# A change to a kernel

A Trainium2 kernel in raw Bass. Each change is traced through the code before it is run; then its result is given, and at the end why.

## The inputs

From the reference program:

~~~python
kernel_name = 'mk_prb_d1_jaxref_r8_70d9e1'
~~~

The reference program's inputs, by name, type and shape:

~~~text
L0_attn_hidden_states: float32 [1, 2048, 256]
L0_attn_Wq: float32 [256, 256]
L0_attn_bq: float32 [256]
L0_attn_Wk: float32 [256, 256]
L0_attn_bk: float32 [256]
L0_attn_Wv: float32 [256, 256]
L0_attn_bv: float32 [256]
L0_attn_Wo: float32 [256, 256]
L0_attn_bo: float32 [256]
L0_ffn_router_w: float32 [8, 256]
L0_ffn_gate_w: float32 [8, 176, 256]
L0_ffn_up_w: float32 [8, 176, 256]
L0_ffn_down_w: float32 [8, 256, 176]
~~~

## The kernel

This version passes the check below. Parts that the changes do not touch are left out, as marked.

~~~python
from contextlib import ExitStack
import concourse.bass as bass
from concourse import mybir
ALU = mybir.AluOpType
ACT = mybir.ActivationFunctionType
AX = mybir.AxisListType
F32 = mybir.dt.float32
BF16 = mybir.dt.bfloat16
I32 = mybir.dt.int32
U32 = mybir.dt.uint32
P = 128
S, HID, HEADS = 2048, 256, 16
DH = HID // HEADS
NT = S // P
HC = HID // P
START = -(-S // 10)
RECENT = S // 4
NK = START + RECENT
E, I = 8, 176
IH = I // 2
EPS = 1e-5
SCALE = DH ** -0.5
NSLOT = NT + E - 1
QB = 512
NQB = S // QB
CHUNKS = [(0, P, 0), (P, START - P, 1)] + [
    (START + P * j, P, (S - RECENT) // P + j) for j in range(RECENT // P)]
NCH = len(CHUNKS)
KR = 6 * DH
KM = KR + 2
UNITS = NCH * NQB
RING = 3
VW = 32
LOADS = 12 * 16
ORDER = 2 * ("SMSSMSMP" + "SMSSMSMP" + "SMSSMSP")
assert (ORDER.count("S"), ORDER.count("M"), ORDER.count("P")) == (UNITS, NT, NCH)
ROUNDS = (HEADS - 4) // RING
XR = 4
XB = 6
XROUNDS = (NSLOT - 1 - XB) // XR
XE = XB + XR * XROUNDS
C_ID, C_TRI, C_ONE, C_CNT = 0, P, 2 * P, 3 * P
C_REV = C_CNT + NT
C_SLOT = C_REV + E
C_END = C_SLOT + NSLOT
def layer(nc, x_d, wqk_d, wv_d, wo_d, bqk_d, bvo_d, rt_d, gu_d, dn_d, tab_d, const_d,
          q_dram, k_dram, o_dram, sum_dram, recip_dram, xs_dram, y_dram, out_d):
    with ExitStack() as ctx:
        def sb(name, shape, dt=F32):
            return ctx.enter_context(nc.sbuf_tensor(name, shape, dt))
        def sem(name):
            return ctx.enter_context(nc.semaphore(name))
        x_sb = sb("x_sb", [P, NT, HID])
        xn = sb("xn", [P, NT, HID])
        y_tok = xn
        xnT = sb("xnT", [P, HC, S])
        attnT = xnT
# ... lines 58 to 65 left out
        gu = sb("gu", [P, E * HC * 2 * I])
        dn = sb("dn", [IH, E * 2 * HID])
        probs = sb("probs", [P, RING, S])
        rot = probs[:, :, :].rearrange("p r (a n) -> p r a n", a=4)
        recips = tab
        q_op = [sb(f"q_op{n}", [KM, S], BF16) for n in range(RING)]
        k_op = [sb(f"k_op{n}", [KM, NK], BF16) for n in range(RING)]
        v_all = sb("v_all", [P, HEADS * NCH * VW])
        v_op = [sb(f"v_op{n}", [P, NCH * VW]) for n in range(RING)]
# ... lines 75 to 83 left out
        rstd = sb("rstd", [P, NT])
        mx = sb("mx", [P, RING, NT])
        neg = sb("neg", [P, RING, 2 * NT], BF16)
        neg_row = sb("neg_row", [2 * NT, RING, P], BF16)
# ... lines 88 to 100 left out
        row_of = sb("row_of", [P, NT], U32)
        ys = [sb(f"ys{n}", [P, HID]) for n in range(XR)]
        temps = probs[:, :, :].rearrange("p r n -> p (r n)")
        xsT, th, ga, hid, hidT = [], [], [], [], []
        at = 0
        for n in range(2):
            for group, rows, size in ((xsT, P, HC * P), (th, P, I), (ga, P, I), (hid, P, I), (hidT, IH, 2 * P)):
                group.append(temps[0:rows, at:at + size])
                at += size
        logits_T = o_st[0]
        xs = [o_st[n // 2][:, HID * (n % 2):HID * (n % 2) + HID] for n in range(XR)]
        prob = [probs[:, 0, :], dn[:, 0:S], probs[:, 1, :], probs[:, 2, :],
                wqk[:].rearrange("p w n -> p (w n)"), gu[:, 0:S]]
        ps = ctx.enter_context(nc.psum_tensor("ps", [P, 8 * 512], F32))
        def bank(n):
            return ps[:, 512 * n:512 * n + 512]
        turned_neg = ps[0:2 * NT, 2048 - P // 2:2048].bitcast(BF16)
        ident, tri, ones = (const[:, c:c + P] for c in (C_ID, C_TRI, C_ONE))
        x_in = [sem(f"x_in{g}") for g in range(4)]
        const_in, wqk_in, tab_in = sem("const_in"), sem("wqk_in"), sem("tab_in")
# ... lines 121 to 132 left out
        parts_stored = [sem(f"parts_stored{n}") for n in range(2)]
# ... lines 134 to 140 left out
        xs_turned, xsT_ready, gu_done, tanh_done, half_done, hid_done = (
            sem(n) for n in ("xs_turned", "xsT_ready", "gu_done", "tanh_done", "half_done", "hid_done"))
        hid_turned, hidT_ready, down_done, ys_ready = (
            sem(n) for n in ("hid_turned", "hidT_ready", "down_done", "ys_ready"))
        gathered = sem("gathered")
        qk_loaded, v_loaded = sem("qk_loaded"), sem("v_loaded")
        max_scored, max_reduced = sem("max_scored"), sem("max_reduced")
# ... lines 148 to 156 left out
        PROJ = [(0, 0, START, 0)] + [(1, QB * b, QB, QB * b) for b in range(NQB)] + [
            (0, S - RECENT, RECENT, START)]
        NPROJ = len(PROJ)
        PBANKS = [(0, 1), (2, 3), (5, 6)]
        VBANKS = (4, 7)
        LOW_ON_POOL = (2, 3, 4)
        V_AFTER = {2: (0, 1), 4: (2, 3), 5: (4, 5)}
        V_READ_AT = {3: (0, 1), 4: (2, 3), 5: (4, 5)}
        RANK_AT = 1
        def wait_lowest(engine, u):
            if u in LOW_ON_POOL:
                engine.wait_ge(lo_on_pool, LOW_ON_POOL.index(u) + 1)
            else:
                engine.wait_ge(lo_ready, u + 1 - len([n for n in LOW_ON_POOL if n < u]))
        def form_lowest(engine, u):
            n, r = PROJ[u][2], u % RING
            engine.wait_ge(mid_ready, u + 1)
            engine.tensor_tensor(parts[:, u % 2, 2, :, 0:n], rot[:, r, 1:4:2, 0:n], parts[:, u % 2, 1, :, 0:n],
                                 ALU.subtract).then_inc(lo_on_pool if u in LOW_ON_POOL else lo_ready, 1)
        block = ctx.enter_context(nc.Block())
        @block.sync
        def _(sp):
# ... lines 179 to 190 left out
            def store_part(u, part):
                is_q, t0, n, c0 = PROJ[u]
                if part < 2:
                    sp.wait_ge((hi_ready, mid_ready)[part], u + 1)
                else:
                    wait_lowest(sp, u)
                dst = (q_dram if is_q else k_dram)[part, :, c0:c0 + n].rearrange("(p two) n -> p two n", two=2)
                sp.dma_start(dst, parts[:, u % 2, part, :, 0:n]).then_inc(parts_stored[u % 2], 16)
            sp.wait_ge(zero_filled, 16)
            sp.dma_start(gu[:], gu_d).then_inc(expert_w_in, 16)
            sp.dma_start(dn[:], dn_d).then_inc(expert_w_in, 16)
            sp.dma_start(wo[:], wo_d).then_inc(wo_in, 16)
            for u in range(NPROJ):
                for part in range(3):
                    store_part(u, part)
            def load_head(h, slot):
                for term, part in enumerate((0, 0, 0, 1, 1, 2)):
                    sp.dma_start(q_op[slot][DH * term:DH * term + DH, :],
                                 q_dram[part, bass.ds(h * DH, DH), :]).then_inc(qk_loaded, 16)
                for term, part in enumerate((0, 1, 2, 0, 1, 0)):
                    sp.dma_start(k_op[slot][DH * term:DH * term + DH, :],
                                 k_dram[part, bass.ds(h * DH, DH), :]).then_inc(qk_loaded, 16)
            def load_xs(t, slot):
                sp.dma_start(xs[slot], xs_dram[bass.ds(t * P, P), :]).then_inc(xs_in[slot], 16)
            def store_ys(t, slot):
                sp.wait_ge(ys_ready, t + 1)
                sp.dma_start(y_dram[bass.ds(t * P, P), :], ys[slot][:]).then_inc(ys_stored[slot], 16)
            def expert_step(t, slot, load=True, store=True):
                if load:
                    sp.wait_ge(xs_turned, t + 1)
                    load_xs(t + XR, slot)
                if store:
                    store_ys(t - 2, (slot - 2) % XR)
            for t in range(XR):
                expert_step(t, t, store=t >= 2)
            for n in range(2):
                sp.wait_ge(parts_stored[n], 48 * len(range(n, NPROJ, 2)))
            load_head(0, 0)
            with sp.Fori(1, (NSLOT - XR) // XR) as i:
                for j in range(XR):
                    expert_step(i * XR + j, j)
            load_head(1, 1)
            for t in range((NSLOT - XR) // XR * XR, NSLOT + 2):
                expert_step(t, t % XR, load=t + XR < NSLOT)
            def load_neg(h, slot):
                sp.wait_ge(neg_copied, h + 1)
                sp.dma_start(q_op[slot][KR:KM, :].rearrange("s (t p) -> s t p", p=P),
                             neg_row[:, slot, :]).then_inc(neg_loaded, 16)
            def store_o(h, slot):
                sp.wait_ge(o_copied, h + 1)
                sp.dma_start(sum_dram[bass.ds(h, 1), :].rearrange("a (b n) -> (a b) n", b=NQB),
                             o_st[slot][DH:P:VW, :]).then_inc(sum_stored, 16)
                for b in range(NQB):
                    sp.dma_start(o_dram[bass.ds(h * DH, DH), QB * b:QB * b + QB],
                                 o_st[slot][VW * b:VW * b + DH, :]).then_inc(o_stored, 16)
                sp.wait_ge(sum_stored, (h + 1) * 16)
                sp.dma_start(sum_c[:, slot, :], sum_dram[bass.ds(h, 1), :].rearrange("a (p f) -> (a p) f", p=P)
                             ).then_inc(sum_in, 16)
            def store_recip(h, slot):
                sp.wait_ge(recip_done, h + 1)
                sp.dma_start(recip_dram[bass.ds(h, 1), :].rearrange("a (p f) -> (a p) f", p=P),
                             recip_c[:, slot, :]).then_inc(recip_stored, 16)
            def head_step(h, k, first=False, load=True, turn=True):
                if load:
                    if not first:
                        sp.wait_ge(scored, h * UNITS)
                    load_head(h + 2, (k + 2) % RING)
                if not first:
                    store_o(h - 1, (k - 1) % RING)
                if turn:
                    load_neg(h + 1, (k + 1) % RING)
                if not first:
                    store_recip(h - 1, (k - 1) % RING)
            def load_attn(h0, h1, done):
                m, p0, p1 = h0 * DH // P, h0 * DH % P, (h1 - 1) * DH % P + DH
                sp.wait_ge(o_stored, 16 * NQB * h1)
                sp.dma_start(attnT[p0:p1, m, :], o_dram[h0 * DH:h1 * DH, :]).then_inc(done, 16)
                sp.wait_ge(recip_stored, 16 * h1)
                for h in range(h0, h1):
                    sp.dma_start(recips[h * DH % P:h * DH % P + DH, m, :],
                                 recip_dram[h:h + 1, :].broadcast_to([DH, S])).then_inc(done, 16)
            load_neg(0, 0)
            head_step(0, 0, first=True)
            head_step(1, 1)
            with sp.Fori(0, ROUNDS) as i:
                for j in range(RING):
                    head_step(i * RING + 2 + j, (2 + j) % RING)
            head_step(14, 2, load=False)
            load_attn(0, HEADS // 2, attn_in[0])
            head_step(15, 0, load=False, turn=False)
            load_attn(HEADS // 2, HEADS - 1, attn_in[1])
            store_o(15, 0)
# ... lines 283 to 291 left out
        def _(pool):
# ... lines 293 to 298 left out
            for n in range(RING):
                pool.memset(k_op[n][KR:KM, :], 1.0).then_inc(ones_ready, 1)
                pool.wait_ge(ones_ready, n + 1)
            pool.memset(v_all[:], 1.0).then_inc(ones_ready, 1)
# ... lines 303 to 310 left out
            for t in range(XR):
                pool.dma_start(xs[t], xs_dram[P * t:P * t + P, :]).then_inc(xs_first, 16)
            for u in LOW_ON_POOL[1:]:
                form_lowest(pool, u)
            def copy_v(h, slot):
                pool.tensor_copy(v_op[slot][:], v_all[:, bass.ds(h * (NCH * VW), NCH * VW)]
                                 ).then_inc(v_loaded, 1)
            pool.wait_ge(v_read, NCH)
            for h in range(RING):
                copy_v(h, h)
            for n in range(XR):
                pool.wait_ge(ys_stored[n], 16 * len(range(n, NSLOT, XR)))
            for t in range(NT):
                pool.indirect_dma_start(
                    out=y_tok[:, t, :], out_offset=None, in_=y_dram,
                    in_offset=bass.IndirectOffsetOnAxis(ap=row_of[:, t:t + 1], axis=0)
                ).then_inc(gathered, 16)
            pool.wait_ge(wv_in, 32)
# ... lines 329 to 338 left out
        def _(pe):
            pe.wait_ge(const_in, 16)
            for pair in range(NT // 2):
# ... lines 342 to 345 left out
                for m in range(HC):
                    for j in range(2):
                        ins = pe.transpose(bank(b)[:, 256 * m + P * j:256 * m + P * j + P],
                                           xn[:, 2 * pair + j, P * m:P * m + P], ident)
                ins.then_inc(xT_in_psum, 1)
            pe.wait_ge(rt_in, 16)
            for b in range(NQB):
                pe.wait_ge(xnT_ready, 2 * b + 2)
                for m in range(HC):
                    ins = pe.matmul(bank(4)[VW * b:VW * b + VW, :], rt[:, VW * m:VW * m + VW],
                                    xnT[:, m, QB * b:QB * b + QB], start=m == 0, stop=m == HC - 1)
            ins.then_inc(logits_T_ready, 1)
            pe.wait_ge(logits_T_copied, 1)
            for j in range(QB // P):
                ins = pe.transpose(bank(7)[:, P * j:P * j + P], logits_T[:, P * j:P * j + P], ident)
            ins.then_inc(logits_ready, 1)
            def project_v(c):
                c0, rows, tile = CHUNKS[c]
                if c == 0:
                    pe.wait_ge(wv_in, 32)
                if c == 1:
                    pe.wait_ge(rank_read, 1)
                if c >= 2:
                    pe.wait_ge(v_read, c - 1)
                for m in range(HC):
                    ins = pe.matmul(bank(VBANKS[c % 2])[0:rows, 0:HID], xnT[:, m, P * tile:P * tile + rows],
                                    wv[:, HID * m:HID * m + HID], start=m == 0, stop=m == HC - 1)
                ins.then_inc(v_in_psum, 1)
            pe.wait_ge(wqk_in, 32)
            for u, (is_q, t0, n, c0) in enumerate(PROJ):
                if u == RANK_AT:
                    pe.wait_ge(hot_ready, 1)
                    hot = te["hot"][:].rearrange("p t e -> p (t e)")
                    pe.matmul(bank(7)[:, 0:NT * E], tri, hot, start=True, stop=True)
                    pe.matmul(bank(7)[:, NT * E:2 * NT * E], ones, hot, start=True,
                              stop=True).then_inc(rank_ready, 1)
                if u >= RING:
                    pe.wait_ge(proj_read, 4 * (u - RING + 1))
                for odd in range(2):
                    for m in range(HC):
                        ins = pe.matmul(bank(PBANKS[u % RING][odd])[:, 0:n],
                                        wqk[:, is_q, HID * m + P * odd:HID * m + P * odd + P],
                                        xnT[:, m, t0:t0 + n], start=m == 0, stop=m == HC - 1)
                ins.then_inc(proj_ready, 1)
                for c in V_AFTER.get(u, ()):
                    project_v(c)
            def turn_rows(t, b, slot, rnd, static_first=False):
                if isinstance(t, int) and t < XR:
                    pe.wait_ge(xs_first, 16 * XR)
                else:
                    pe.wait_ge(xs_in[slot], rnd * 16)
                if not static_first:
                    pe.wait_ge(xsT_ready, t - 1)
                for m in range(HC):
                    ins = pe.transpose(bank(2 + b)[:, P * m:P * m + P], xs[slot][:, P * m:P * m + P], ident)
                ins.then_inc(xs_turned, 1)
            def gate_up(t, b, free=True):
                e = pe.value_load(expert[0:1, bass.ds(t, 1)], min_val=0, max_val=E - 1)
                pe.wait_ge(xsT_ready, t + 1)
                if free:
                    pe.wait_ge(hid_done, t - 1)
                for m in range(HC):
                    ins = pe.matmul(bank(b)[:, 0:2 * I], xsT[b][:, P * m:P * m + P],
                                    gu[:, bass.ds(e * (HC * 2 * I) + 2 * I * m, 2 * I)],
                                    start=m == 0, stop=m == HC - 1)
                ins.then_inc(gu_done, 1)
            def down(t, b, free=True):
                e = pe.value_load(expert[0:1, bass.ds(t, 1)], min_val=0, max_val=E - 1)
                pe.wait_ge(hidT_ready, t + 1)
                if free:
                    pe.wait_ge(ys_ready, t - 1)
                for m in range(2):
                    ins = pe.matmul(bank(6 + b)[:, 0:HID], hidT[b][:, P * m:P * m + P],
                                    dn[:, bass.ds(e * (2 * HID) + HID * m, HID)],
                                    start=m == 0, stop=m == 1)
                ins.then_inc(down_done, 1)
            def turn_hidden(t, b, free=True):
                pe.wait_ge(hid_done, t + 1)
                if free:
                    pe.wait_ge(hidT_ready, t - 1)
                for m in range(2):
                    ins = pe.transpose(bank(4 + b)[0:IH, P * m:P * m + P], hid[b][:, IH * m:IH * m + IH], ident)
                ins.then_inc(hid_turned, 1)
            def expert_step(s, j, rnd):
                static = isinstance(s, int)
                if not static or s < NSLOT:
                    gate_up(s, j % 2, not static or s >= 2)
                if not static or s + 1 < NSLOT:
                    turn_rows(s + 1, (j + 1) % 2, (j + 1) % XR, rnd, static and s + 1 < 2)
                if not static or s >= 2:
                    down(s - 2, j % 2, not static or s >= 4)
                if not static or 1 <= s <= NSLOT:
                    turn_hidden(s - 1, (j + 1) % 2, not static or s >= 3)
            pe.wait_ge(proj_read, 4 * NPROJ)
            pe.wait_ge(v_read, NCH)
            pe.wait_ge(expert_w_in, 32)
            turn_rows(0, 0, 0, 0, True)
            for s in range(XB):
                expert_step(s, s % XR, (s + 1) // XR)
            with pe.Fori(0, XROUNDS) as i:
                for j in range(XB, XB + XR):
                    expert_step(i * XR + j, j % XR, i + (j + 1) // XR)
            for s in range(XE, NSLOT + 2):
                expert_step(s, s % XR, (s + 1) // XR)
            def max_tile(h, t, slot, head0=False):
                if not head0 or t >= 2:
                    pe.wait_ge(max_reduced, h * NT + t - 1)
                if t == 3 and not head0:
                    pe.wait_ge(neg_copied, h)
                if t == 1 and not head0:
                    turn_neg(h - 1, (slot - 1) % RING)
                at = 1024 * (t % 2)
                for c0, n in ((0, 512), (512, NK - 512)):
                    ins = pe.matmul(ps[:, at + c0:at + c0 + n], q_op[slot][0:KR, P * t:P * t + P],
                                    k_op[slot][0:KR, c0:c0 + n], start=True, stop=True)
                ins.then_inc(max_scored, 1)
            def turn_neg(h, slot):
                pe.wait_ge(neg_ready, h + 1)
                pe.transpose(turned_neg, neg[:, slot, :], id16[:]).then_inc(neg_turned, 1)
            def pv(h, c, slot, head0=False):
                rows = CHUNKS[c][1]
                pe.wait_ge(exp_done, h * UNITS + NQB * (c + 1))
                if c == 0:
                    pe.wait_ge(v_loaded, h + 1)
                    if not head0:
                        pe.wait_ge(o_copied, h)
                for b in range(NQB):
                    ins = pe.matmul(bank(7)[VW * b:VW * b + VW, :], v_op[slot][0:rows, VW * c:VW * c + VW],
                                    prob[c][0:rows, QB * b:QB * b + QB],
                                    start=c == 0, stop=c == NCH - 1)
                ins.then_inc(pv_done, 1)
            def head_step(h, k, first=False, rest_of_next=True, start_after=True):
                u = j = p = 0
                for what in ORDER:
                    if what == "S":
                        c, b = divmod(u, NQB)
                        c0, rows, _ = CHUNKS[c]
                        if not (first and u < RING):
                            pe.wait_ge(exp_done, h * UNITS + u - (RING - 1))
                        if u == 0:
                            pe.wait_ge(neg_loaded, (h + 1) * 16)
                        pe.matmul(bank(4 + u % RING)[0:rows, :], k_op[k][:, c0:c0 + rows],
                                  q_op[k][:, QB * b:QB * b + QB], start=True, stop=True).then_inc(scored, 1)
                        u += 1
                    elif what == "M":
                        if j < NT // 2 and rest_of_next:
                            max_tile(h + 1, NT // 2 + j, (k + 1) % RING)
                        if j >= NT // 2 and start_after:
                            if j == NT // 2:
                                pe.wait_ge(qk_loaded, (h + 3) * LOADS)
                            max_tile(h + 2, j - NT // 2, (k + 2) % RING)
                        if j == NT // 2 + 1 and rest_of_next and not start_after:
                            pe.wait_ge(max_reduced, (h + 2) * NT)
                            turn_neg(h + 1, (k + 1) % RING)
                        j += 1
                    else:
                        if p > 0:
                            pv(h, p - 1, k, first)
                        elif not first:
                            pv(h - 1, NCH - 1, (k - 1) % RING)
                        p += 1
            pe.wait_ge(ones_ready, RING + 1)
            pe.wait_ge(hidT_ready, NSLOT)
            pe.wait_ge(ys_ready, NSLOT)
            pe.wait_ge(qk_loaded, 2 * LOADS)
            for t in range(NT):
                max_tile(0, t, 0, head0=True)
            for t in range(NT // 2):
                max_tile(1, t, 1)
            head_step(0, 0, first=True)
            head_step(1, 1)
            with pe.Fori(0, ROUNDS) as i:
                for j in range(RING):
                    head_step(i * RING + 2 + j, (2 + j) % RING)
            head_step(14, 2, start_after=False)
            head_step(15, 0, rest_of_next=False, start_after=False)
            pv(15, NCH - 1, 0)
            pe.wait_ge(wo_in, 16)
            pe.wait_ge(exp_done, HEADS * UNITS)
            pe.wait_ge(o_copied, HEADS)
            for m in range(HC):
                for t in range(NT):
                    pe.wait_ge(attn_ready, NQB * m + t // 4 + 1)
                    ins = pe.matmul(ps[:, HID * t:HID * t + HID], attnT[:, m, P * t:P * t + P],
                                    wo[:, HID * m:HID * m + HID], start=m == 0 and t % 2 == 0,
                                    stop=m == HC - 1, skip_group_check=True)
                    if m == HC - 1 and t % 2 == 1:
                        ins.then_inc(out_proj, 1)
        @block.vector
        def _(dve):
            steps = [0]
            def step(ins):
                steps[0] += 1
                ins.then_inc(dve_step, 1)
            def settle():
                dve.wait_ge(dve_step, steps[0])
            def moments(g):
                dve.wait_ge(x_in[g], 16)
                for t in range(4 * g, 4 * g + 4):
                    step(dve.bn_stats(stats[:, t, :], x_sb[:, t, :]))
                settle()
                for t in range(4 * g, 4 * g + 4):
                    step(dve.bn_aggr(mv[:, t, :], stats[:, t, :]))
                settle()
                dve.tensor_scalar(var[:, 4 * g:4 * g + 4], mv[:, 4 * g:4 * g + 4, 1], EPS, None,
                                  ALU.add).then_inc(var_ready, 1)
            def normalize(g):
                dve.wait_ge(std_ready, g + 1)
                step(dve.reciprocal(rstd[:, 4 * g:4 * g + 4], std[:, 4 * g:4 * g + 4]))
                settle()
                for t in range(4 * g, 4 * g + 4):
                    ins = dve.tensor_scalar(xn[:, t, :], x_sb[:, t, :], mv[:, t, 0:1], rstd[:, t:t + 1],
                                            ALU.subtract, ALU.mult)
                ins.then_inc(xn_ready, 1)
# ... lines 560 to 564 left out
            dve.wait_ge(const_in, 16)
            dve.tensor_copy(id16[:], ident).then_inc(id16_ready, 1)
            for s_ in scan + tiles:
                step(dve.memset(s_[:], 0.0))
            def over_tokens(ap):
                return ap.rearrange("p (a e) -> p a e", a=1).broadcast_to([P, NT, E])
            def over_experts(ap):
                return ap.rearrange("p (t a) -> p t a", a=1).broadcast_to([P, NT, E])
            rev = over_tokens(const[:, C_REV:C_REV + E])
            dve.wait_ge(logits_ready, 1)
            dve.tensor_copy(te["logit"][:].rearrange("p (b j) e -> p j b e", b=NQB),
                            bank(7).rearrange("p (j b w) -> p j b w", b=NQB, w=VW)[:, :, :, 0:E]
                            ).then_inc(logits_read, 1)
            dve.wait_ge(logits_read, 1)
            step(dve.tensor_reduce(tk["top"][:], te["logit"][:], AX.X, ALU.max))
            settle()
            step(dve.tensor_tensor(te["best"][:], te["logit"][:], over_experts(tk["top"][:]), ALU.is_equal))
            settle()
            step(dve.tensor_tensor(te["rev"][:], te["best"][:], rev, ALU.mult))
            settle()
            step(dve.tensor_reduce(tk["pick"][:], te["rev"][:], AX.X, ALU.max))
            settle()
            dve.tensor_tensor(te["hot"][:], over_experts(tk["pick"][:]), rev, ALU.is_equal
# ... lines 588 to 597 left out
            def route():
# ... lines 599 to 617 left out
                settle()
                step(dve.tensor_reduce(tiles[0][:, E:2 * E], more[:], AX.X, ALU.add))
                settle()
                for n, shift in enumerate((1, 2, 4)):
# ... lines 622 to 631 left out
                settle()
                step(dve.tensor_reduce(tk["row"][:], te["mine"][:], AX.X, ALU.add))
                ends = tiles[3][:, E:2 * E - 1].rearrange("p (a e) -> p a e", a=1)
                step(dve.tensor_tensor(
# ... lines 636 to 638 left out
                settle()
                step(dve.tensor_reduce(expert_f[:], past[:], AX.X, ALU.add))
                settle()
                step(dve.tensor_copy(expert[:], expert_f[:]))
                dve.tensor_copy(row_of[:], tk["row"][:]).then_inc(route_ready, 1)
            def products(u):
                is_q, t0, n, c0 = PROJ[u]
                r = u % RING
                dve.wait_ge(proj_ready, u + 1)
                if u >= RING:
                    wait_lowest(dve, u - RING)
                for into, odd, fn in ((0, 0, 0), (1, 1, 1), (2, 0, 1), (3, 1, 0)):
                    col = HC * is_q + odd
                    ins = dve.scalar_tensor_tensor(rot[:, r, into, 0:n], bank(PBANKS[r][odd])[:, 0:n],
                                                   bqk[:, col:col + 1], tab[:, fn, t0:t0 + n],
                                                   ALU.add, ALU.mult)
                    ins.then_inc(proj_read, 1)
            def turn(u):
                n, r = PROJ[u][2], u % RING
                dve.wait_ge(proj_read, 4 * (u + 1))
                dve.tensor_tensor(rot[:, r, 0, 0:n], rot[:, r, 0, 0:n], rot[:, r, 1, 0:n], ALU.subtract
                                  ).then_inc(turned_ready, 1)
                dve.tensor_tensor(rot[:, r, 2, 0:n], rot[:, r, 2, 0:n], rot[:, r, 3, 0:n], ALU.add
                                  ).then_inc(turned_ready, 1)
            def rest(u):
                n, r = PROJ[u][2], u % RING
                dve.wait_ge(turned_ready, 2 * (u + 1))
                dve.wait_ge(hi_ready, u + 1)
                dve.tensor_tensor(rot[:, r, 1:4:2, 0:n], rot[:, r, 0:4:2, 0:n], parts[:, u % 2, 0, :, 0:n],
                                  ALU.subtract).then_inc(rest_ready, 1)
            v_view = v_all[:].rearrange("p (h c w) -> p h c w", h=HEADS, c=NCH)
            def add_bv(c):
                rows = CHUNKS[c][1]
                dve.wait_ge(v_in_psum, c + 1)
                dve.tensor_tensor(v_view[0:rows, :, c, 0:DH],
                                  bank(VBANKS[c % 2])[0:rows, 0:HID].rearrange("p (h d) -> p h d", h=HEADS),
                                  bvo[0:rows, 0:HID].rearrange("p (h d) -> p h d", h=HEADS),
                                  ALU.add).then_inc(v_read, 1)
            dve.wait_ge(wqk_in, 32)
            dve.wait_ge(tab_in, 16)
            dve.wait_ge(ones_ready, RING + 1)
            dve.wait_ge(wv_in, 32)
            for u in range(NPROJ + 1):
                if u == RANK_AT - 1:
                    route()
                if u < NPROJ:
                    products(u)
                if u > 0:
                    rest(u - 1)
                if u < NPROJ:
                    turn(u)
                if u > 0 and u - 1 not in LOW_ON_POOL:
                    form_lowest(dve, u - 1)
                for c in V_READ_AT.get(u, ()):
                    add_bv(c)
            def expert_step(s, b):
                static = isinstance(s, int)
                if not static or s < NSLOT:
                    dve.wait_ge(tanh_done, s + 1)
                    if not static or s >= 2:
                        dve.wait_ge(hid_done, s - 1)
                    dve.scalar_tensor_tensor(ga[b], th[b], 1.0, bank(b)[:, 0:I], ALU.add, ALU.mult
                                             ).then_inc(half_done, 1)
                    dve.wait_ge(half_done, s + 1)
                    if not static or s >= 2:
                        dve.wait_ge(hid_turned, s - 1)
                    dve.scalar_tensor_tensor(hid[b], ga[b], 0.5, bank(b)[:, I:2 * I], ALU.mult, ALU.mult
                                             ).then_inc(hid_done, 1)
                if not static or 1 <= s <= NSLOT:
                    dve.wait_ge(hid_turned, s)
                    if not static or s >= 3:
                        dve.wait_ge(down_done, s - 2)
                    dve.tensor_copy(hidT[1 - b], bank(4 + 1 - b)[0:IH, 0:2 * P]).then_inc(hidT_ready, 1)
            for s in range(XB):
                expert_step(s, s % 2)
            with dve.Fori(0, XROUNDS) as i:
                for j in range(XB, XB + XR):
                    expert_step(i * XR + j, j % 2)
            for s in range(XE, NSLOT + 1):
                expert_step(s, s % 2)
            def reduce_tile(h, t, slot):
                dve.wait_ge(max_scored, h * NT + t + 1)
                at = 1024 * (t % 2)
                dve.tensor_reduce(mx[:, slot, t:t + 1], ps[:, at:at + NK], AX.X, ALU.max
                                  ).then_inc(max_reduced, 1)
            def negate(h, slot):
                dve.wait_ge(max_reduced, (h + 1) * NT)
                dve.tensor_scalar(neg[:, slot, 0:NT], mx[:, slot, :], -1.0, None, ALU.mult
                                  ).then_inc(neg_hi, 1)
                dve.wait_ge(neg_hi, h + 1)
                dve.scalar_tensor_tensor(neg[:, slot, NT:2 * NT], mx[:, slot, :], -1.0,
                                         neg[:, slot, 0:NT], ALU.mult, ALU.subtract
                                         ).then_inc(neg_ready, 1)
            def copy_neg(h, slot, early=False):
                dve.wait_ge(neg_turned, h + 1)
                if not early:
                    dve.wait_ge(neg_loaded, (h - 2) * 16)
                dve.tensor_copy(neg_row[:, slot, :], turned_neg).then_inc(neg_copied, 1)
            def invert(h, slot):
                dve.wait_ge(sum_in, (h + 1) * 16)
                if not (isinstance(h, int) and h == 0):
                    dve.wait_ge(recip_stored, h * 16)
                dve.reciprocal(recip_c[:, slot, :], sum_c[:, slot, :]).then_inc(recip_done, 1)
            def head_step(h, k, rest_of_next=True, start_after=True, early=False):
                if rest_of_next:
                    for t in range(NT // 2, NT):
                        reduce_tile(h + 1, t, (k + 1) % RING)
                    negate(h + 1, (k + 1) % RING)
                if start_after:
                    for t in range(2):
                        reduce_tile(h + 2, t, (k + 2) % RING)
                if rest_of_next:
                    copy_neg(h + 1, (k + 1) % RING, early)
                if start_after:
                    for t in range(2, NT // 2):
                        reduce_tile(h + 2, t, (k + 2) % RING)
                if not (isinstance(h, int) and h == 0):
                    invert(h - 1, (k - 1) % RING)
            for t in range(NT):
                reduce_tile(0, t, 0)
            negate(0, 0)
            for t in range(NT // 2):
                reduce_tile(1, t, 1)
                if t == 1:
                    copy_neg(0, 0, early=True)
            head_step(0, 0, early=True)
            head_step(1, 1, early=True)
            with dve.Fori(0, ROUNDS) as i:
                for j in range(RING):
                    head_step(i * RING + 2 + j, (2 + j) % RING)
            head_step(14, 2, start_after=False)
            dve.wait_ge(residual_ready, 1)
            dve.wait_ge(gathered, 16 * NT)
            for t in range(NT):
                dve.scalar_tensor_tensor(x_sb[:, t, :], y_tok[:, t, :], tk["weight"][:, t:t + 1],
                                         x_sb[:, t, :], ALU.mult, ALU.add).then_inc(y_added, 1)
            invert(14, 2)
            def divide(m):
                for b in range(NQB):
                    cols = slice(QB * b, QB * b + QB)
                    dve.tensor_tensor(attnT[:, m, cols], attnT[:, m, cols], recips[:, m, cols], ALU.mult
                                      ).then_inc(attn_ready, 1)
# ... lines 781 to 786 left out
            for pair in range(NT // 2):
                dve.wait_ge(out_proj, pair + 1)
                both = x_sb[:, 2 * pair:2 * pair + 2, :].rearrange("p t d -> p (t d)")
                dve.tensor_tensor(both, bank(pair), both, ALU.add).then_inc(out_ready, 1)
        @block.scalar
        def _(act):
            def root(g):
                act.wait_ge(var_ready, g + 1)
                act.activation(std[:, 4 * g:4 * g + 4], var[:, 4 * g:4 * g + 4], ACT.Sqrt
                               ).then_inc(std_ready, 1)
            def copy_xT(pair):
                act.wait_ge(xT_in_psum, pair + 1)
                act.copy(xnT[:, :, 2 * P * pair:2 * P * pair + 2 * P],
                         bank(pair % 4).rearrange("p (m n) -> p m n", m=HC)).then_inc(xnT_ready, 1)
            root(0)
            for g in range(1, 4):
# ... lines 803 to 806 left out
            copy_xT(7)
            act.wait_ge(logits_T_ready, 1)
            act.copy(logits_T[:], bank(4)).then_inc(logits_T_copied, 1)
            act.wait_ge(gap_ready, 1)
            act.activation(tk["ratio"][:], tk["gap"][:], ACT.Exp).then_inc(ratio_ready, 1)
            def highest(u):
                n, r = PROJ[u][2], u % RING
                act.wait_ge(turned_ready, 2 * (u + 1))
                if u >= 2:
                    act.wait_ge(parts_stored[u % 2], 48 * (u // 2))
                act.copy(parts[:, u % 2, 0, :, 0:n], rot[:, r, 0:4:2, 0:n]).then_inc(hi_ready, 1)
            def middle(u):
                n, r = PROJ[u][2], u % RING
                act.wait_ge(rest_ready, u + 1)
                act.copy(parts[:, u % 2, 1, :, 0:n], rot[:, r, 1:4:2, 0:n]).then_inc(mid_ready, 1)
            for u in range(NPROJ):
                highest(u)
                middle(u)
            def copy_rows(t, b, static_first=False):
                act.wait_ge(xs_turned, t + 1)
                if not static_first:
                    act.wait_ge(gu_done, t - 1)
                act.copy(xsT[b], bank(2 + b)[:, 0:HC * P]).then_inc(xsT_ready, 1)
            def expert_step(s, j, rnd):
                static = isinstance(s, int)
                b = j % 2
                if not static or s < NSLOT:
                    act.wait_ge(gu_done, s + 1)
                    if not static or s >= 2:
                        act.wait_ge(half_done, s - 1)
                    act.activation(th[b], bank(b)[:, 0:I], ACT.Tanh, scale=0.5).then_inc(tanh_done, 1)
                if not static or s + 1 < NSLOT:
                    copy_rows(s + 1, 1 - b, static and s + 1 < 2)
                if not static or s >= 2:
                    slot = (j - 2) % XR
                    act.wait_ge(down_done, s - 1)
                    if not static or rnd > 0:
                        act.wait_ge(ys_stored[slot], rnd * 16)
                    act.copy(ys[slot][:], bank(6 + b)[:, 0:HID]).then_inc(ys_ready, 1)
            copy_rows(0, 0, True)
            for s in range(XB):
                expert_step(s, s % XR, (s - 2) // XR)
            with act.Fori(0, XROUNDS) as i:
                for j in range(XB, XB + XR):
                    expert_step(i * XR + j, j % XR, i + (j - 2) // XR)
            for s in range(XE, NSLOT + 2):
                expert_step(s, s % XR, (s - 2) // XR)
            def copy_o(h, slot):
                act.wait_ge(pv_done, (h + 1) * NCH)
                if not (isinstance(h, int) and h == 0):
                    act.wait_ge(o_stored, h * (16 * NQB))
                act.copy(o_st[slot][:], bank(7)).then_inc(o_copied, 1)
            def head_step(h, k, first=False):
                for u in range(UNITS):
                    c, b = divmod(u, NQB)
                    rows = CHUNKS[c][1]
                    if b == 0 and not first:
                        act.wait_ge(pv_done, h * NCH + (c + 1 - NCH))
                    act.wait_ge(scored, h * UNITS + u + 1)
                    act.activation(prob[c][0:rows, QB * b:QB * b + QB], bank(4 + u % RING)[0:rows, :],
                                   ACT.Exp, scale=SCALE).then_inc(exp_done, 1)
                    if u == NQB and not first:
                        copy_o(h - 1, (k - 1) % RING)
            head_step(0, 0, first=True)
            head_step(1, 1)
            with act.Fori(0, ROUNDS) as i:
# ... lines 873 to 877 left out
def _tables():
# ... lines 879 to 883 left out
    tab = np.stack([np.tile(cos, (P // (DH // 2), 1)), np.tile(sin, (P // (DH // 2), 1))], axis=1)
# ... lines 885 to 892 left out
def kernel(L0_attn_hidden_states, L0_attn_Wq, L0_attn_bq, L0_attn_Wk, L0_attn_bk, L0_attn_Wv, L0_attn_bv,
# ... lines 894 to 898 left out
    def turned(w):
        w = np.asarray(w)
        return w.T.reshape(HC, P, -1).transpose(1, 0, 2).reshape(P, -1)
    def column(b):
        return np.asarray(b).reshape(HC, P).T
    wk, wq, bk, bq = (np.asarray(a) for a in (L0_attn_Wk, L0_attn_Wq, L0_attn_bk, L0_attn_bq))
    gate_up = np.concatenate([np.asarray(L0_ffn_gate_w), np.asarray(L0_ffn_up_w)], axis=1)
    gate_up = gate_up.transpose(0, 2, 1).reshape(E, HC, P, 2 * I).transpose(2, 0, 1, 3).reshape(P, -1)
    down = np.asarray(L0_ffn_down_w).transpose(0, 2, 1).reshape(E, 2, IH, HID).transpose(2, 0, 1, 3)
    tab, const = _tables()
    arrays = {
# ... lines 910 to 916 left out
        "gu": gate_up,
        "dn": down.reshape(IH, -1),
        "tab": tab,
        "const": const,
# ... lines 921 to 923 left out
    ins = [nc.dram_tensor(n, a.shape, F32, kind="ExternalInput").ap() for n, a in arrays.items()]
    scratch = [nc.dram_tensor(n, shape, dt, kind="Internal").ap() for n, shape, dt in (
# ... lines 926 to 929 left out
    out = nc.dram_tensor("out", (S, HID), F32, kind="ExternalOutput").ap()
# ... lines 931 to 934 left out
~~~

## The check

Each version is built for the chip and then run in the instruction-level simulator with its race detector on. The run must end, and the outputs must be finite and agree with the reference within bounds. A version can fail by a data race, a semaphore race, a deadlock, NaN or inf, wrong values, a read of memory that it has not written, or a refusal by the build. The simulator fills memory that was never written with NaN and refuses most reads of bytes that still belong to an earlier tile.

## Change 1, to the kernel above

~~~diff
--- before.py
+++ after.py
@@ -39,6 +39,8 @@
 XB = 6
 XROUNDS = (NSLOT - 1 - XB) // XR
 XE = XB + XR * XROUNDS
+assert XE - XB == NT
+EARLY_MAX = 6 * 512
 C_ID, C_TRI, C_ONE, C_CNT = 0, P, 2 * P, 3 * P
 C_REV = C_CNT + NT
 C_SLOT = C_REV + E
@@ -223,9 +225,10 @@
                     store_ys(t - 2, (slot - 2) % XR)
             for t in range(XR):
                 expert_step(t, t, store=t >= 2)
-            for n in range(2):
-                sp.wait_ge(parts_stored[n], 48 * len(range(n, NPROJ, 2)))
-            load_head(0, 0)
+                if t == 1:
+                    for n in range(2):
+                        sp.wait_ge(parts_stored[n], 48 * len(range(n, NPROJ, 2)))
+                    load_head(0, 0)
             with sp.Fori(1, (NSLOT - XR) // XR) as i:
                 for j in range(XR):
                     expert_step(i * XR + j, j)
@@ -415,7 +418,7 @@
                 if free:
                     pe.wait_ge(ys_ready, t - 1)
                 for m in range(2):
-                    ins = pe.matmul(bank(6 + b)[:, 0:HID], hidT[b][:, P * m:P * m + P],
+                    ins = pe.matmul(bank(4 + b)[:, 0:HID], hidT[b][:, P * m:P * m + P],
                                     dn[:, bass.ds(e * (2 * HID) + HID * m, HID)],
                                     start=m == 0, stop=m == 1)
                 ins.then_inc(down_done, 1)
@@ -424,12 +427,20 @@
                 if free:
                     pe.wait_ge(hidT_ready, t - 1)
                 for m in range(2):
-                    ins = pe.transpose(bank(4 + b)[0:IH, P * m:P * m + P], hid[b][:, IH * m:IH * m + IH], ident)
+                    ins = pe.transpose(bank(2 + b)[0:IH, HC * P + P * m:HC * P + P * m + P], hid[b][:, IH * m:IH * m + IH], ident)
                 ins.then_inc(hid_turned, 1)
+            def early_max_tile(t):
+                pe.wait_ge(max_reduced, t)
+                for c0, n in ((0, 512), (512, NK - 512)):
+                    ins = pe.matmul(ps[:, EARLY_MAX + c0:EARLY_MAX + c0 + n], q_op[0][0:KR, bass.ds(t * P, P)],
+                                    k_op[0][0:KR, c0:c0 + n], start=True, stop=True)
+                ins.then_inc(max_scored, 1)
             def expert_step(s, j, rnd):
                 static = isinstance(s, int)
                 if not static or s < NSLOT:
                     gate_up(s, j % 2, not static or s >= 2)
+                if not static:
+                    early_max_tile(s - XB)
                 if not static or s + 1 < NSLOT:
                     turn_rows(s + 1, (j + 1) % 2, (j + 1) % XR, rnd, static and s + 1 < 2)
                 if not static or s >= 2:
@@ -442,17 +453,17 @@
             turn_rows(0, 0, 0, 0, True)
             for s in range(XB):
                 expert_step(s, s % XR, (s + 1) // XR)
+            pe.wait_ge(qk_loaded, LOADS)
             with pe.Fori(0, XROUNDS) as i:
                 for j in range(XB, XB + XR):
                     expert_step(i * XR + j, j % XR, i + (j + 1) // XR)
             for s in range(XE, NSLOT + 2):
                 expert_step(s, s % XR, (s + 1) // XR)
-            def max_tile(h, t, slot, head0=False):
-                if not head0 or t >= 2:
-                    pe.wait_ge(max_reduced, h * NT + t - 1)
-                if t == 3 and not head0:
+            def max_tile(h, t, slot):
+                pe.wait_ge(max_reduced, h * NT + t - 1)
+                if t == 3:
                     pe.wait_ge(neg_copied, h)
-                if t == 1 and not head0:
+                if t == 1:
                     turn_neg(h - 1, (slot - 1) % RING)
                 at = 1024 * (t % 2)
                 for c0, n in ((0, 512), (512, NK - 512)):
@@ -508,8 +519,6 @@
             pe.wait_ge(hidT_ready, NSLOT)
             pe.wait_ge(ys_ready, NSLOT)
             pe.wait_ge(qk_loaded, 2 * LOADS)
-            for t in range(NT):
-                max_tile(0, t, 0, head0=True)
             for t in range(NT // 2):
                 max_tile(1, t, 1)
             head_step(0, 0, first=True)
@@ -691,8 +700,14 @@
                     form_lowest(dve, u - 1)
                 for c in V_READ_AT.get(u, ()):
                     add_bv(c)
+            def early_reduce_tile(t):
+                dve.wait_ge(max_scored, t + 1)
+                dve.tensor_reduce(mx[:, 0, bass.ds(t, 1)], ps[:, EARLY_MAX:EARLY_MAX + NK], AX.X, ALU.max
+                                  ).then_inc(max_reduced, 1)
             def expert_step(s, b):
                 static = isinstance(s, int)
+                if not static:
+                    early_reduce_tile(s - XB)
                 if not static or s < NSLOT:
                     dve.wait_ge(tanh_done, s + 1)
                     if not static or s >= 2:
@@ -708,7 +723,7 @@
                     dve.wait_ge(hid_turned, s)
                     if not static or s >= 3:
                         dve.wait_ge(down_done, s - 2)
-                    dve.tensor_copy(hidT[1 - b], bank(4 + 1 - b)[0:IH, 0:2 * P]).then_inc(hidT_ready, 1)
+                    dve.tensor_copy(hidT[1 - b], bank(2 + 1 - b)[0:IH, HC * P:HC * P + 2 * P]).then_inc(hidT_ready, 1)
             for s in range(XB):
                 expert_step(s, s % 2)
             with dve.Fori(0, XROUNDS) as i:
@@ -754,8 +769,6 @@
                         reduce_tile(h + 2, t, (k + 2) % RING)
                 if not (isinstance(h, int) and h == 0):
                     invert(h - 1, (k - 1) % RING)
-            for t in range(NT):
-                reduce_tile(0, t, 0)
             negate(0, 0)
             for t in range(NT // 2):
                 reduce_tile(1, t, 1)
@@ -819,9 +832,10 @@
                 n, r = PROJ[u][2], u % RING
                 act.wait_ge(rest_ready, u + 1)
                 act.copy(parts[:, u % 2, 1, :, 0:n], rot[:, r, 1:4:2, 0:n]).then_inc(mid_ready, 1)
-            for u in range(NPROJ):
+            for u in range(NPROJ - 1):
                 highest(u)
                 middle(u)
+            highest(NPROJ - 1)
             def copy_rows(t, b, static_first=False):
                 act.wait_ge(xs_turned, t + 1)
                 if not static_first:
@@ -842,8 +856,9 @@
                     act.wait_ge(down_done, s - 1)
                     if not static or rnd > 0:
                         act.wait_ge(ys_stored[slot], rnd * 16)
-                    act.copy(ys[slot][:], bank(6 + b)[:, 0:HID]).then_inc(ys_ready, 1)
+                    act.copy(ys[slot][:], bank(4 + b)[:, 0:HID]).then_inc(ys_ready, 1)
             copy_rows(0, 0, True)
+            middle(NPROJ - 1)
             for s in range(XB):
                 expert_step(s, s % XR, (s - 2) // XR)
             with act.Fori(0, XROUNDS) as i:
~~~

### Trace

1. The hunks, in diff order.
 - Constants: `assert XE - XB == NT` and `EARLY_MAX = 6 * 512`.
 - SP: `load_head(0, 0)` and its `parts_stored` waits move to after `expert_step(1)`.
 - PE `down`: output moves from bank 6+b to bank 4+b.
 - PE `turn_hidden`: output moves from bank 4+b to columns 256:512 of bank 2+b.
 - PE `early_max_tile`: banks 6 and 7, `max_reduced`, `max_scored`, inside the dynamic loop. A `qk_loaded` wait goes before that loop.
 - PE and DVE: head 0's sixteen `max_tile`/`reduce_tile` calls go; `max_tile` loses `head0`.
 - DVE: `early_reduce_tile` writes `mx[:, 0, ds(t,1)]`; the `hidT` copy reads bank 2+(1-b), columns 256:512.
 - ACT: `middle(NPROJ - 1)` moves behind `copy_rows(0)`; the `ys` copy reads bank 4+b.

2. Constants. NT=16, NSLOT=23, XROUNDS=(23-1-6)//4=4, XE=22, so XE-XB=16 and the assert holds. START=205 and NK=717, so the early scores occupy columns 3072:3789. The two matmuls write 512 columns in bank 6 and 205 in bank 7; neither crosses a bank.

3. Does the moved `load_head` block SP on something that needs SP? NPROJ=6, so the waits are 144 on each `parts_stored`. All stores were issued by SP before the expert steps. SP reaches t=1 after `xs_turned` 2, meaning PE has run `turn_rows(1)` following `gate_up(0)`, which needs `copy_rows(0)`. That copy needs `xs_first` from Pool and `expert_w_in`, issued before `store_part`. PE's `v_read` 6 comes from `add_bv(4)` and `add_bv(5)` at u=5, ahead of DVE's u=6, which is where `mid_ready` 6 is needed. ACT then runs `middle(5)` and everything drains. The first `xs` slots needing SP are slots 4 and up; slots 4 and 5 load before the new waits, and `turn_rows(6)` is served by SP's t=2. No cycle appears.

4. Does `copy_rows(0)`, now ahead of `middle(5)`, overwrite live `rot` data? `temps` and `rot` share `probs`. `xsT[0]` is columns 0:256, which is ring slot 0, part 0. `middle(5)` reads slot 2, columns 4096 and up, while temps end at 2080. Slot 0's last user is u=3: `middle(3)` waited `rest_ready` 4, covering `rest(3)` and, through `rest(3)`'s wait for `hi_ready` 4, ACT's own `highest(3)`. `ga[0]` at 432:608 touches part 1 of slot 0, which Pool's `form_lowest(3)` reads. `highest(5)` waits `parts_stored[1]` ≥ 96, which covers storing u=3's lowest part, and DVE's `rest(5)` waits `hi_ready` 6 before any `ga`. Closed.

5. The `qk_loaded` wait. LOADS=192 is exactly head 0's twelve DMAs of 16. `load_head(1, 1)` is issued only after SP's loop, behind `xs_turned` 20, which PE produces after passing the wait. No other increment can meet it.

6. Early max, by hand. s=6: t=0, PE waits `max_reduced` ≥ 0, writes banks 6/7, `max_scored`=1; DVE waits 1, reduces, `max_reduced`=1. s=13: t=7, PE waits 7, DVE waits 8. s=21: t=15, PE waits 15, DVE waits 16. PE's wait at step s needs DVE's start of step s-1; DVE's start of step s needs PE's `gate_up(s)`, which waits `hid_done` s-1 from DVE step s-2. No circle. Banks 6 and 7 last held projections and V; PE waited `proj_read` 24 and `v_read` 6. `negate(0, 0)` waits 16.

7. Removed blocks. `max_tile(1, 0)` waits 15 and writes banks 0/1, after PE's `hidT_ready` 23 and `ys_ready` 23 cover the expert reads. `max_tile(1, 1)` waits 16, so the last early read of banks 6/7 is done before scores and `pv` reuse them. This is ordered.

8. `down` in bank 4+b: ACT reads it after `down_done` s-1, and PE reuses it after `ys_ready` t-1. Nothing else uses banks 4/5 in this phase. Closed.

9. Shared banks 2 and 3. PE's order in step s is `gate_up(s)`, `turn_rows(s+1)`, `down(s-2)`, `turn_hidden(s-1)`. Both transposes go to bank 2+(s+1)%2. First question: can `turn_rows(s+1)` write while DVE still reads that bank's old hidden half? Its last content is hidden s-3, copied at `hidT_ready` s-2. `down(s-3)` in PE step s-1 waited for that value, so this pair is ordered.

10. Second question: can `turn_hidden(s-1)` write while ACT's `copy_rows(s+1)` reads the same bank? Take s=1: `turn_rows(2)` fills bank 2 columns 0:256 and gives `xs_turned` 3. ACT runs `tanh(1)`, then `copy_rows(2)` reading `bank(2 + b)[:, 0:HC * P]`, signalled by `xsT_ready` 3. PE skips `down`, then `turn_hidden(0)` waits only `hid_done` ≥ 1 and writes bank 2 columns 256:512, partitions 0:88. `hid_done` 1 follows `tanh(0)`, not `copy_rows(2)`. PE's first wait for `xsT_ready` 3 is in `gate_up(2)`, one step later.

11. A steady trip, s=10: `turn_rows(11)` writes bank 3; `down(8)` waits `hidT_ready` 9 and `ys_ready` 7; `turn_hidden(9)` waits `hid_done` 10 and `hidT_ready` 8, then writes bank 3. ACT's `copy_rows(11)` comes after `tanh(10)`; none of the PE waits reaches it. Also, DVE's `hidT` copy of slot 9 reads bank 3 with nothing ordering it against that ACT read. At s=21 it is the same with `copy_rows(22)`.

12. Do disjoint columns excuse this? The Trainium skill's PSUM page says two engines on one bank and the same 32-partition quadrant collide even at disjoint columns, ACT read against TensorE write included, with wrong data for the reader. Quadrants 0 to 2 are common. The kernel elsewhere respects that: `turned_neg` is columns 448:512 of bank 3, tile t=3 writes columns 0:205 there, yet `if t == 3` waits `neg_copied`. Before the change, `turn_hidden` had banks 4/5 to itself.

13. Dynamic slices `q_op[0][0:KR, bass.ds(t * P, P)]` and `mx[:, 0, bass.ds(t, 1)]` stay within 2048 and 16. DVE's reduce has one PSUM input and an SBUF output, which is legal.

14. Weighing. The counts, the aliasing and the moved loads close. What stays open is PE's `turn_hidden(s-1)`, and DVE's `hidT` copy after it, against ACT's `copy_rows(s+1)` in one bank, unordered from s=1 on; bytes are disjoint, so values would hold only if bank sharing were ignored. The forecast is a data race of the PSUM-bank kind, with some chance that the detector compares bytes alone.

Verdict before the run: it fails with a data race (chance of passing: 32 in 100).

### Result

The version failed with a data race.

~~~text
PsumBankConflict: PSUM bank conflict (core 0): Activation READ(ps) and the earlier PE WRITE(ps) both use PSUM bank 2, partitions 0-31, and nothing orders them: the earlier instruction is PE instruction #94 and engine Activation is only synchronized with PE instructions through #92.
Prior Instruction I-991 :  PE Matmult out=[dt.float32@ps_set+1408:[[4096, 88], [1, 128]]] in=[dt.float32@const_set:[[431, 128], [1, 128]], dt.float32@probs_set+696:[[6144, 128], [1, 88]]] start_tensor_calc=True stop_tensor_calc=True is_transpose=True tile_size=(128, 128) tile_position=(0, 0)  update:S[hid_turned]++1
Current Instruction I-3773 : ACT TensorCopy wait:S[gu_done]>=1 out=[dt.float32@probs_set:[[6144, 128], [1, 256]]] in=[dt.float32@ps_set+1024:[[4096, 128], [1, 256]]]  update:S[xsT_ready]++1
~~~

## Trying a fix

Step 10 found it: PE #94, `turn_hidden(0)`'s second transpose at `ps` offset 1408, and ACT's I-3773, `copy_rows(2)` reading bank 2 from 1024. `turn_hidden(t)` must first wait for `xsT_ready` t+3, which also orders step 11's DVE read through `hid_turned`.

~~~diff
--- before.py
+++ after.py
@@ -425,4 +425,5 @@
             def turn_hidden(t, b, free=True):
                 pe.wait_ge(hid_done, t + 1)
+                pe.wait_ge(xsT_ready, min(t + 3, NSLOT) if isinstance(t, int) else t + 3)
                 if free:
                     pe.wait_ge(hidT_ready, t - 1)
~~~

In step s the new wait reaches s+2, exactly `copy_rows(s+1)`, whose rows PE turned just before; ACT needs nothing from the pending `turn_hidden(s-1)`, so no cycle forms. The dynamic maximum is 23 and the static tail is capped there. DVE's read follows `hid_turned`, hence the ACT read. The remaining risk is a second fault in the early maxima or the moved `middle(5)`; their traced orders close, so a pass is likely. Chance of passing: 86 in 100.

The patched version passed the check.

The run confirms that the added `xsT_ready` wait clears the bank conflict and deadlocks nowhere; the patched version was not run on a chip. It cures the fault and keeps the change's early maxima. It gives up the overlap of `turn_hidden(s-1)` with ACT's `tanh(s)` and `copy_rows(s+1)`. From s=22 on the wait adds nothing, since `gate_up(22)` already waits for 23. No run tested the change's other hunks alone.

## Why change 1 failed

The rule that decides the case is the Trainium skill's, from its PSUM page: two engines in one bank and 32-partition quadrant at once raise an error even at disjoint columns, and a colliding read mostly gets wrong data. A chip would be harmed when the accesses overlap (not run). Before the change, `bank(4 + b)` kept the hidden transposes apart from ACT's reads of the turned rows.

The trace in hindsight. The verdict before the run was right. Steps 10 and 12 decided it and hold. Step 5 is false in "behind `xs_turned` 20": `Fori(1, (NSLOT - XR) // XR)` runs i = 1 to 3, so the last trip is t = 15 and waits for 16. The step's conclusion stands, since the turns before PE's `qk_loaded` wait raise `xs_turned` only to 7. Step 3's "slots 4 and up" and "slots 4 and 5" must be read as tiles: `load_xs` puts tiles 4 and 5 into `xs` slots 0 and 1, and the step's argument stands. Step 14's doubt whether the detector compares bytes alone is settled: it counts banks. Step 11's second pair, DVE's `hidT` copy against ACT's read, still shares a bank in the patched version, but is now ordered through `xsT_ready` and `hid_turned`.

To carry over. When a change packs two engines' PSUM traffic into different columns of one bank, check that every access by one engine is ordered against the other's by bank and 32-partition quadrant, not by columns.
